# A change to a kernel

A Trainium2 kernel in raw Bass for eight cores. Each change is traced through the code before it is run; then its result is given, and at the end why.

## The inputs

From the reference program:

~~~python
kernel_name = 'mk_flamingo_gated_d4_seqx_r8_3bc8b9'
~~~

The reference program's inputs, by name, type and shape, before any split over the cores:

~~~text
x: float32 [16, 64, 512]
ctx_4096: float32 [16, 64, 512]
mask_1x1xSxS2_ff0: float32 [1, 1, 64, 64]
g_xattn: float32 [4]
g_ffn: float32 [4]
L0_xattn_Wq: float32 [512, 512]
L0_xattn_bq: float32 [512]
L0_xattn_Wk: float32 [512, 512]
L0_xattn_bk: float32 [512]
L0_xattn_Wv: float32 [512, 512]
L0_xattn_bv: float32 [512]
L0_ffn_router_w: float32 [8, 512]
L0_ffn_router_b: float32 [8]
L0_ffn_A: float32 [8, 16, 512]
L0_ffn_Bm: float32 [8, 512, 16]
L1_xattn_Wq: float32 [512, 512]
L1_xattn_Wk: float32 [512, 128]
L1_xattn_Wv: float32 [512, 128]
L1_xattn_Wo: float32 [512, 512]
L1_ffn_W: float32 [512, 512]
L1_ffn_bias: float32 [512]
L1_ffn_A: float32 [16, 16, 512]
L1_ffn_Bf: float32 [16, 512, 16]
L1_ffn_coeffs: float32 [16]
L1_ffn_scales: float32 [16]
L2_xattn_q_proj_w: float32 [4096, 512]
L2_xattn_k_proj_w: float32 [1024, 512]
L2_xattn_v_proj_w: float32 [1024, 512]
L2_xattn_o_proj_w: float32 [512, 4096]
L2_xattn_q_norm_w: float32 [128]
L2_xattn_k_norm_w: float32 [128]
L2_ffn_w_gate: float32 [1376, 512]
L2_ffn_w_up: float32 [1376, 512]
L2_ffn_w_down: float32 [512, 1376]
L3_xattn_Wq: float32 [1536, 512]
L3_xattn_Wk: float32 [384, 512]
L3_xattn_Wv: float32 [384, 512]
L3_xattn_Wo: float32 [512, 1536]
L3_ffn_w_gate_up: float32 [2752, 512]
L3_ffn_w_down: float32 [512, 1376]
~~~

## The kernel

This version passes the check below. Parts that the changes do not touch are left out, as marked.

~~~python
from contextlib import ExitStack
import numpy as np
import concourse.bass as bass
from concourse import mybir
F32 = mybir.dt.float32
F32R = mybir.dt.float32r
ALU = mybir.AluOpType
ACT = mybir.ActivationFunctionType
AX = mybir.AxisListType
CORES = 8
P = 128
B, S, D = 16, 64, 512
TOK = B * S
T = TOK // P
KC = D // P
HALF = TOK // 2
OWN_B = B // CORES
assert OWN_B * S == P and T == CORES
EPS = 1e-5
L0_H, L0_HD = 16, 32
HT = L0_H // 4
PAIRS = L0_H // 2
E_BUFS = 3
F0_E, F0_R, F0_SCALING = 8, 16, 8.0 / 16
F0_N = F0_E + P
# ... lines 26 to 28 left out
FF_CUTS = [(0, 512), (512, 512), (1024, FF - 1024)]
FF_BLOCKS = -(-FF // P)
REP = 4
L2_KV, L2_HD = 8, 128
L3_KV, L3_HD = 4, 96
L3_KVD = L3_KV * L3_HD
PIECE = 2048
# ... lines 36 to 42 stand in the diff
    gate_up = [(f"{m}{c}", i, KC * n) for c, (_, n) in enumerate(FF_CUTS) for i, m in enumerate("gu")]
    down = [(f"d{c}", 2, -(-n // P) * D) for c, (_, n) in enumerate(FF_CUTS)]
    return gate_up + down
FF_PIECES = ff_pieces()
FF_COLS = sum(n for _, _, n in FF_PIECES)
def plan_stream():
# ... lines 49 to 52 left out
    queue = pieces("l0v", "l1kv", "l2k0", "l2k1") + f2("g0", "u0", "g1", "g2") + pieces("f0", "l1q") + f2("u1", "d0", "d1")
# ... lines 54 to 58 left out
    return queue + pieces(*(f"f3{n}" for n, _, _ in FF_PIECES))
# ... lines 60 to 62 left out
def piece_size(name):
    sizes = {"l1kv": 2 * KC * P, "f0": KC * F0_N + D} | {f"l3kv{i}": KC * L3_KVD for i in range(2)}
    sizes |= {f"l3q{j}": KC * REP * L3_HD for j in range(L3_KV)} | {f"f3{n}": size for n, _, size in FF_PIECES}
    return sizes.get(name, PIECE)
CONST, CONST_COLS = {}, 0
for _n, _w in [("ident", P), ("swap", P), ("pair", P), ("ones", P), ("before", F0_E * F0_E), ("parity", 2)]:
# ... lines 69 to 78 stand in the diff
    parts = {}
    for name, shape in sizes.items():
        n = int(np.prod(shape))
        part = region[:, at:at + n]
        if len(shape) > 1:
# ... lines 84 to 88 left out
class Ring:
    def __init__(self, psum, banks, ready, drained):
        self.psum, self.banks, self.ready, self.drained = psum, banks, ready, drained
        self.at, self.n = {}, 0
    def fill(self, pe, key):
        n, depth = self.n, len(self.banks)
        self.at[key] = n
        self.n += 1
        if n >= depth:
            pe.wait_ge(self.drained[n % depth], n // depth)
        return self.psum[:, self.banks[n % depth], :]
    def filled(self, eng, key):
        n = self.at[key]
        eng.wait_ge(self.ready, n + 1)
        return self.psum[:, self.banks[n % len(self.banks)], :]
    def bank(self, key):
        return self.psum[:, self.banks[self.at[key] % len(self.banks)], :]
    def out(self, key):
        return self.drained[self.at[key] % len(self.banks)]
    def copied(self, eng, key):
        n, depth = self.at[key], len(self.banks)
        eng.wait_ge(self.drained[n % depth], n // depth + 1)
def build(nc, x_d, ctx_d, l0w_d, stream_d, f2_d, params_d, consts_d, out):
# ... lines 112 to 119 left out
    with ExitStack() as top:
        def sb(name, shape, dt=F32, scope=top):
            return scope.enter_context(nc.sbuf_tensor(name, shape, dt))
        def sem(name):
            return top.enter_context(nc.semaphore(name))
# ... lines 125 to 128 left out
        ctx_own = sb("ctx_own", [P, KC, P])
        consts = sb("consts", [P, CONST_COLS])
        params = sb("params", [P, PARAM_COLS])
# ... lines 132 to 140 left out
        er_w = sb("er_w", [P, 2])
        qk_norm = sb("qk_norm", [P, 1])
# ... lines 143 to 147 left out
        l0_mx = sb("l0_mx", [P, S])
        l0_mxb = sb("l0_mxb", [P, S])
# ... lines 150 to 160 left out
        m, _ = carve(area_ar, {"ctx_hi": (KC, TOK), "ctx_lo": (KC, TOK), "xa_hi": (KC, HALF), "xa_lo": (KC, HALF),
                               "wk_hi": (KC, D), "wk_lo": (KC, D), "wq_hi": (KC, D), "wq_lo": (KC, D)})
        ctx_hi, ctx_lo, xa_hi, xa_lo = m["ctx_hi"], m["ctx_lo"], m["xa_hi"], m["xa_lo"]
        wk_hi, wk_lo, wq_hi, wq_lo = m["wk_hi"], m["wk_lo"], m["wq_hi"], m["wq_lo"]
        m, b0 = carve(area_b, {"k": (HT, TOK), "q": (2, TOK), "e": (E_BUFS, 2, T, S), "own": (L0_H, S)})
        l0_k, l0_q, l0_e, l0_own = m["k"], m["q"], m["e"], m["own"]
        m, _ = carve(area_b, {"x": (T - 1, D)}, 14 * TOK)
        x_others = m["x"]
# ... lines 169 to 176 left out
        m, _ = carve(area_b, {"ctx": (KC, TOK), "wk": (KC, D), "wq": (KC, D)})
        ctx_in, wk_in, wq_in = m["ctx"], m["wk"], m["wq"]
# ... lines 179 to 181 left out
        l1, a1 = carve(area_a, {"k": (2, P), "vt": (P,), "v": (OWN_B, 4, 2 * L1_HD), "q": (L1_REP, P), "d": (4, 2 * L1_REP, S),
                                "pt": (4, L1_REP, P), "o": (L1_REP, P), "xa": (2, P), "y": (D,),
                                "mx": (4, 8), "sm": (4, 8), "rs": (4, 8)}, a0)
        f0, _ = carve(area_a, {"h": (P,), "logit": (F0_E,), "p": (F0_E,), "m": (1,), "beats": (F0_E, F0_E), "ties": (F0_E, F0_E),
                               "rank": (F0_E,), "w": (F0_E,), "hw": (P,), "t": (P,)}, a1)
        l0o, a1o = carve(area_a, {"v": (D,), "out": (D,)}, a1)
        assert a1o <= 12 * TOK
        l0_v, l0_out = l0o["v"], l0o["out"]
        l2, a5 = carve(area_a, {"q": (L2_KV, REP, P), "qs": (2, REP, L2_HD), "d": (2, REP, S), "pt": (2, 2, P), "o": (2, REP, P), "sq": (REP, L2_HD),
                                "ss": (L2_KV, REP), "rms": (L2_KV, REP), "rq": (L2_KV, REP), "mx": (2, REP), "sm": (2, REP), "rs": (2, REP)}, a0)
        ff, a2 = carve(area_a, {"e": (2, D), "h": (3, D), "t": (FF_BLOCKS, P)}, a0)
        m, a3 = carve(area_ar, {"hi": (FF_BLOCKS, P), "lo": (FF_BLOCKS, P), "x_hi": (KC, P), "x_lo": (KC, P)}, a2)
# ... lines 194 to 198 left out
        f2_w, f2_t = area_b, area_br
        def const(name):
            at, n = CONST[name]
            return consts[:, at:at + n]
# ... lines 203 to 209 stand in the diff
        wq_in_sem = [sem(f"wq_in{i}") for i in range(2)]
        ring_in = [sem(f"ring_in{i}") for i in range(SLOTS)]
        f2_in = [sem(f"f2_in{i}") for i in range(len(FF_PIECES))]
        wk_hi_done, wq_hi_done, ctx_hi_done = sem("wk_hi_done"), sem("wq_hi_done"), sem("ctx_hi_done")
        wk_ready, wq_ready, ctx_ready = sem("wk_ready"), sem("wq_ready"), sem("ctx_ready")
        exponent_ready, var_ready, rstd_ready, xn_ready, x_hi_done = (sem(n) for n in ("exponent_ready", "var_ready", "rstd_ready", "xn_ready", "x_hi_done"))
        tanh_ready, er_ready = sem("tanh_ready"), sem("er_ready")
        l0_first_ready, l0_m_ready, mx_ready, l0_exp, l0_added, l0_own_ready = (sem(n) for n in ("l0_first_ready", "l0_m_ready", "mx_ready", "l0_exp", "l0_added", "l0_own_ready"))
        l0_below_ready, l0_f_ready, l0_part_ready, l0_fs_ready, l0_p_ready = (sem(f"l0_{n}") for n in ("below_ready", "f_ready", "part_ready", "fs_ready", "p_ready"))
        pool_chain = sem("pool_chain")
        f0_shifted, f0_exp, f0_hw_ready = sem("f0_shifted"), sem("f0_exp"), sem("f0_hw_ready")
        v_zeroed, zeroed, zeros_read = sem("v_zeroed"), sem("zeroed"), sem("zeros_read")
        l2_k_meaned, l2_rk_ready, l2_ks_ready, qk_ready = (sem(n) for n in ("l2_k_meaned", "l2_rk_ready", "l2_ks_ready", "qk_ready"))
        l1_exp, l1_p_ready = sem("l1_exp"), sem("l1_p_ready")
        l2_squared, l2_meaned, l2_rq_ready, l2_shifted, l2_exp, l2_p_ready, l2_o_read = (sem(f"l2_{n}") for n in ("squared", "meaned", "rq_ready", "shifted", "exp", "p_ready", "o_read"))
        l3_xs_ready, l3_exp, l3_p_ready, l3_o_read = (sem(f"l3_{n}") for n in ("xs_ready", "exp", "p_ready", "o_read"))
        abs_ready, abs_row_ready, w_scaled = sem("abs_ready"), sem("abs_row_ready"), sem("w_scaled")
        rounded, f2_ready = sem("rounded"), sem("f2_ready")
        f2_x_hi, f2_h_hi, ff_d_read = sem("f2_x_hi"), sem("f2_h_hi"), sem("ff_d_read")
        dve_chain = sem("dve_chain")
        stored = sem("stored")
        gemm = Ring(psum, (0, 1), sem("gemm_ready"), [sem(f"gemm_drained{i}") for i in range(2)])
        turn = Ring(psum, (4, 5), sem("turn_ready"), [sem(f"turn_drained{i}") for i in range(2)])
        quad = Ring(psum, (2, 3, 6, 7), sem("quad_ready"), [sem(f"quad_drained{i}") for i in range(4)])
        last_read = {}
        f2_mats = [[i for i, (_, m, _) in enumerate(FF_PIECES) if m == k] for k in range(3)]
        def tile_rows(t):
            return X[:, :] if t == 0 else x_others[:, t - 1, :]
        def l0_xt(t):
# ... lines 239 to 245 stand in the diff
            n = i % SLOTS
            return ring[:, n, :] if n < RING else ring_more[:, n - RING, :]
        block = top.enter_context(nc.Block())
        @block.tensor
        def _(pe):
            ident, ones, swap, pair = (const(n) for n in ("ident", "ones", "swap", "pair"))
            def product(dst, terms, first=True, last=True):
                for n, (lhs, rhs) in enumerate(terms):
                    mm = nc.tensor.matmul(dst, lhs, rhs, start=first and n == 0, stop=last and n == len(terms) - 1)
                return mm
            def split_terms(a, b):
                return [(a[0], b[0]), (a[0], b[1]), (a[1], b[0])]
            def weights(name):
                i = piece_at[name]
                pe.wait_ge(ring_in[i % SLOTS], 16 * (i // SLOTS + 1))
                return slot(i)
            def read_by(name, ring_):
                last_read[piece_at[name]] = (ring_.ready, ring_.n)
# ... lines 264 to 267 left out
            def turn_x(i):
                for half in range(2):
# ... lines 270 to 272 left out
                    pe.wait_ge(xn_ready, T + 2 * (i - 1) + half + 1)
# ... lines 274 to 280 left out
            def l0_terms(hi, lo, w_hi, w_lo, kc, ht, half):
                w = tuple(a[:, kc, ht * P:(ht + 1) * P] for a in (w_hi, w_lo))
                x = tuple(a[:, kc, half * HALF:(half + 1) * HALF] for a in (hi, lo))
                return split_terms(w, x)
            pe.wait_ge(zeroed, 1)
            for _ in range(START_WARM):
                mm = nc.tensor.matmul(psum[:, turn.banks[0], :], xn[:, 0, 0:P], xn[:, 0, :], start=True, stop=True)
            mm.then_inc(zeros_read, 1)
            first = [(ht, half) for ht in range(2) for half in range(2)]
            dsts = [quad.fill(pe, ("l0k", *at)) for at in first]
            for kc in range(KC):
                pe.wait_ge(wk_ready, kc + 1)
                pe.wait_ge(ctx_ready, kc + 1)
                for dst, at in zip(dsts, first):
                    mm = product(dst, l0_terms(ctx_hi, ctx_lo, wk_hi, wk_lo, kc, *at), kc == 0, kc == KC - 1)
                    if kc == KC - 1:
                        mm.then_inc(quad.ready, 1)
            def l0_keys(ht, half):
                dst = gemm.fill(pe, ("l0k", ht, half))
                terms = [t for kc in range(KC) for t in l0_terms(ctx_hi, ctx_lo, wk_hi, wk_lo, kc, ht, half)]
                product(dst, terms).then_inc(gemm.ready, 1)
            def l0_turn(t):
                dst = turn.fill(pe, ("l0x", t))
                pe.wait_ge(xn_ready, t + 1)
# ... lines 305 to 321 stand in the diff
                    if t % 4 == 0:
                        (quad if ht < 2 else gemm).copied(pe, ("l0k", ht, t // 4))
                        gemm.copied(pe, ("l0q", ht, t // 4))
                    for r in range(4):
                        part = slice(32 * r, 32 * r + 32)
                        for b in range(2):
                            tok = slice(t * P + b * S, t * P + (b + 1) * S)
                            mm = nc.tensor.matmul(dst[r][b * S:(b + 1) * S, t * S:(t + 1) * S], l0_k[part, ht, tok], l0_q[part, ht % 2, tok],
# ... lines 330 to 370 stand in the diff
                p = PAIRS - 2 + r // 2
                e = l0_e[:, p % E_BUFS, r % 2, :, :].rearrange("p t q -> p (t q)")
                mm = nc.tensor.matmul(dst, pair, e, start=r == 0, stop=r == 3)
                if r == 2:
# ... lines 375 to 380 stand in the diff
                dst = ring_.fill(pe, key) if chunks[0] == 0 else ring_.bank(key)
                mm = product(dst, [(ctx_own[:, kc, :], w[:, kc * D:(kc + 1) * D]) for kc in chunks], chunks[0] == 0, chunks[-1] == KC - 1)
                if chunks[-1] == KC - 1:
                    mm.then_inc(ring_.ready, 1)
                    read_by(f"l2{m}{half}", ring_)
            def l2_swap(half):
                dst = gemm.fill(pe, ("l2vs", half))
                l2_v_ring(half).copied(pe, ("l2v", half))
                nc.tensor.matmul(dst, swap, l2_v[:, 4 * half:4 * half + 4, :].rearrange("p j d -> p (j d)"), start=True, stop=True).then_inc(gemm.ready, 1)
            def l2_turn_keys(half):
                dst = turn.fill(pe, ("l2kt", half))
                pe.wait_ge(l2_ks_ready, half + 1)
# ... lines 393 to 399 stand in the diff
                rows_h = slice(h % 4 * L0_HD, (h % 4 + 1) * L0_HD)
                pe.wait_ge(l0_p_ready, max(1, h // 4))
                for b in range(2):
                    part = slice(b * S, (b + 1) * S)
                    mm = nc.tensor.matmul(dst[b][rows_h, h // 4 * S:(h // 4 + 1) * S], l0_v[part, h * L0_HD:(h + 1) * L0_HD], l0_own[part, h, :],
# ... lines 405 to 429 stand in the diff
            w = weights("f0")
            dst = gemm.fill(pe, "f0y")
# ... lines 432 to 438 stand in the diff
            turned(2)
            for r in range(L1_REP):
                mm = product(dst[:, r * P:(r + 1) * P], [(w[:, kc * D + r * P:kc * D + (r + 1) * P], xT[:, kc, :]) for kc in range(KC)])
            mm.then_inc(gemm.ready, 1)
            read_by("l1q", gemm)
            dst = [quad.fill(pe, ("l1s", g)) for g in range(4)]
# ... lines 445 to 453 left out
            l2_rows(gemm, "v", 1)
# ... lines 455 to 477 left out
            product(dst, [(l1["o"][:, r, :], w[:, r * D:(r + 1) * D]) for r in range(L1_REP)]).then_inc(gemm.ready, 1)
# ... lines 479 to 490 left out
            product(dst, [(l1["xa"][:, c, :], w[:, KC * F1_ER + c * D:KC * F1_ER + (c + 1) * D]) for c in range(2)], first=False).then_inc(gemm.ready, 1)
# ... lines 492 to 506 left out
            def attention(layer, a, hd, groups, p_ready, o_read):
# ... lines 508 to 514 left out
                def scores(j):
# ... lines 516 to 526 left out
                for j in range(groups):
# ... lines 528 to 531 left out
                    product(dst[:, 0:n_q], [(xT[:, kc, :], w[:, kc * n_q:(kc + 1) * n_q]) for kc in range(KC)]).then_inc(quad.ready, 1)
# ... lines 533 to 575 left out
            def feed_forward(layer):
                split = layer == 2
                def matrix(name):
                    if split:
                        i, _, at, n, _ = f2_at[name]
# ... lines 581 to 586 left out
                def gate_up(c):
                    n = FF_CUTS[c][1]
                    for m in "gu":
# ... lines 590 to 592 left out
                        product(dst[:, 0:n], [(x[:, kc, :], w[:, kc * n:(kc + 1) * n]) for kc in range(KC) for x in xs]).then_inc(quad.ready, 1)
# ... lines 594 to 603 left out
                def down(c):
# ... lines 605 to 609 left out
                    last = c == len(FF_CUTS) - 1
# ... lines 611 to 643 left out
            l3_kv(0, (ctx_own, ctx_own))
# ... lines 645 to 648 left out
            for i in range(2):
                read_by(f"l3kv{i}", quad)
# ... lines 651 to 657 left out
            feed_forward(3)
        @block.sync
        def _(sp):
            for kc in range(KC):
# ... lines 662 to 676 stand in the diff
                    n = piece_size(name)
# ... lines 678 to 684 stand in the diff
                    if name == "g1":
                        sp.wait_ge(xn_ready, T)
                    if name == "u1":
                        sp.wait_ge(gemm.ready, gemm.at[("l0s", HT - 1, 3)] + 1)
                    if name == "u2":
                        sp.wait_ge(l0_p_ready, 3)
                    sp.dma_start(f2_w[:, at:at + n], f2_d[:, col:col + n]).then_inc(f2_in[i], 16)
            gemm.copied(sp, ("fy", 3))
            sp.dma_start(out, X[:, :]).then_inc(stored, 16)
            sp.wait_ge(stored, 16)
        @block.gpsimd
        def _(pool):
            nc.gpsimd.memset(minus_half[:, :], -0.5).then_inc(exponent_ready, 1)
            def rest(hi_done, ready, lo, src, hi):
                for kc in range(KC):
                    pool.wait_ge(hi_done, kc + 1)
                    nc.gpsimd.tensor_tensor(lo[:, kc, :], src[:, kc, :], hi[:, kc, :], ALU.subtract).then_inc(ready, 1)
            def root(i, at, n=1):
                pool.wait_ge(var_ready, i + 1)
                nc.gpsimd.tensor_tensor(ln_rstd[:, at:at + n], ln_ve[:, at:at + n], minus_half[:, 0:n], ALU.pow).then_inc(rstd_ready, 1)
            pool.wait_ge(exponent_ready, 1)
# ... lines 706 to 713 stand in the diff
                nonlocal adds
                adds += 1
                ins.then_inc(pool_chain, 1)
                pool.wait_ge(pool_chain, adds)
            def l0_total(ht):
# ... lines 719 to 725 left out
                link(nc.gpsimd.tensor_tensor(both, both, l0_add[:, 1, :, :], ALU.add))
                for n in (4, 2):
                    link(nc.gpsimd.tensor_tensor(both[:, 0:n, :], both[:, 0:n, :], both[:, n:2 * n, :], ALU.add))
# ... lines 729 to 735 left out
            def l2_key_norm(half):
                (gemm, quad)[half].copied(pool, ("l2k", half))
                nc.gpsimd.tensor_scalar(l2_kms[:, half, :], l2_kss[:, half, :], 1.0 / L2_HD, EPS, ALU.mult, ALU.add).then_inc(l2_k_meaned, 1)
# ... lines 739 to 742 left out
                nc.gpsimd.tensor_tensor(k, k, l2_rk[:, half, :].unsqueeze(2).to_broadcast([P, 4, L2_HD]), ALU.mult).then_inc(l2_ks_ready, 1)
# ... lines 744 to 748 left out
            for j in range(L2_KV):
                pool.wait_ge(l2_squared, j + 1)
                nc.gpsimd.tensor_scalar(l2["rms"][:, j, :], l2["ss"][:, j, :], 1.0 / L2_HD, EPS, ALU.mult, ALU.add).then_inc(l2_meaned, 1)
# ... lines 752 to 756 left out
        def _(act):
# ... lines 758 to 760 left out
            def evacuate(ring_, key, dst, src, function=ACT.Copy, **kw):
                copy(dst, src, function, **kw).then_inc(ring_.out(key), 1)
# ... lines 763 to 775 left out
            def l0_hi(t):
                src = turn.filled(act, ("l0x", t))
                if t == T // 2:
                    gemm.filled(act, ("l0k", HT - 1, 1))
                copy(l0_xt(t)[0], by_chunk(src)).then_inc(x_hi_done, 1)
            def l0_queries(ht, half):
                key = ("l0q", ht, half)
                src = gemm.filled(act, key)
                evacuate(gemm, key, l0_q[:, ht % 2, half * HALF:(half + 1) * HALF], src, ACT.Identity, bias=param("bq")[:, ht:ht + 1])
            def f2_abs(step):
                for name in F2_ABS.get(step, ()):
                    i, m, at, n, _ = f2_at[name]
# ... lines 788 to 793 left out
            def l0_first(ht):
                src = l0_score_ring(ht, 0).filled(act, ("l0s", ht, 0))
                if ht:
                    act.wait_ge(l0_m_ready, ht)
                copy(l0_acc.rearrange("p t q -> p (t q)"), src).then_inc(l0_first_ready, 1)
                l0_score_ring(ht, 3).filled(act, ("l0s", ht, 3))
                f2_abs(f"l0s{ht}")
# ... lines 801 to 807 stand in the diff
                    copy(e, e, ACT.Exp, scale=L0_HD ** -0.5).then_inc(l0_exp, 1)
            def l0_last_exps():
                ht = HT - 1
                for r in range(4):
                    l0_score_ring(ht, r).copied(act, ("l0s", ht, r))
# ... lines 813 to 837 stand in the diff
            l0_exps(0)
            l0_queries(2, 0)
# ... lines 840 to 847 stand in the diff
            evacuate(quad, "l0v", l0_v, quad.filled(act, "l0v"))
            act.wait_ge(l0_below_ready, 1)
            copy(l0_f[:, :, :], l0_f[:, :, :], ACT.Exp, scale=L0_HD ** -0.5).then_inc(l0_f_ready, 1)
            l0_last_exps()
            src = gemm.filled(act, "l1kv")
            for i in range(2):
                copy(l1["k"][:, i, :], src[:, 0:P], scale=const("parity")[:, i:i + 1])
            evacuate(gemm, "l1kv", l1["vt"], src[:, P:2 * P])
            def l2_keys(half):
                key = ("l2k", half)
                ring_ = (gemm, quad)[half]
                src = ring_.filled(act, key)
                if half:
                    gemm.copied(act, ("l2k", 0))
                for j in range(4):
                    copy(l2_sq[:, j, :], src[:, j * L2_HD:(j + 1) * L2_HD], ACT.Square, accum_out=l2_kss[:, half, j:j + 1])
                evacuate(ring_, key, l2_kr[:, half, :], src)
            def l2_rows(ring_, key, dst, half):
                evacuate(ring_, key, dst[:, 4 * half:4 * half + 4, :].rearrange("p j d -> p (j d)"), ring_.filled(act, key))
# ... lines 867 to 872 left out
            def l1_values():
# ... lines 874 to 876 left out
                for b in range(OWN_B):
                    for i in range(2):
                        part = slice(i * S, (i + 1) * S)
                        rows = (l1["vt"] if i == b else src[:, 0:P])[part, :].rearrange("p (g i d) -> p g i d", g=4, i=2)[:, :, i, :]
# ... lines 881 to 896 left out
            for g in range(4):
# ... lines 898 to 902 left out
                if g in (1, 2):
                    l2_rows(gemm, ("l2vs", g - 1), l2_vs, g - 1)
                    if g == 1:
                        act.wait_ge(qk_ready, 1)
# ... lines 907 to 913 left out
            act.wait_ge(er_ready, 1)
            copy(l1["xa"][:, 0, :], src[:, 0:P], scale=er_w[:, 0:1])
            evacuate(gemm, "f1a", l1["xa"][:, 1, :], src[:, P:2 * P], scale=er_w[:, 1:2])
            def f2_ternary(i):
                _, _, at, n, _ = f2_at[FF_PIECES[i][0]]
                act.wait_ge(rounded, i + 1)
                copy(f2_t[:, at:at + n], f2_w[:, at:at + n], bias=-MAGIC).then_inc(f2_ready, 1)
# ... lines 921 to 964 left out
            def feed_forward(layer):
# ... lines 966 to 973 left out
                def hidden(c):
                    src = turn.filled(act, ("h", layer, c))
                    dst = ff["hi"] if layer == 2 else ff["t"]
                    for rows, at, n in blocks(c):
                        first = (at - FF_CUTS[c][0] // P) * P
# ... lines 979 to 999 left out
            for half in range(2):
                src, chunks = ln_half(6, half), slice(2 * half, 2 * half + 2)
                evacuate(turn, ("ln", 6, half), xT[:, chunks, :], src)
            for half in range(2):
                src, chunks = xT[:, 2 * half:2 * half + 2, :], slice(2 * half, 2 * half + 2)
                turn.copied(act, ("ln", 6, half))
                copy(l3["xs"][:, chunks, 0:S], src[:, :, S:P])
                copy(l3["xs"][:, chunks, S:P], src[:, :, 0:S]).then_inc(l3_xs_ready, 1)
# ... lines 1008 to 1013 left out
        def _(dve):
            V = nc.vector
            steps = 0
# ... lines 1017 to 1020 left out
            def settle():
                dve.wait_ge(dve_chain, steps)
            def link(ins):
                mark(ins)
                settle()
# ... lines 1026 to 1031 left out
            def normalise(x, slot, t=0):
                V.tensor_scalar(xn[:, slot, :], x, ln_mv[:, t, 0:1], ln_rstd[:, t:t + 1], ALU.subtract, ALU.mult).then_inc(xn_ready, 1)
            def layer_norm(i):
                stats(X[:, :]).then_inc(var_ready, 1)
                inverse(T // 2 + i - 1)
                for half in range(2):
                    cols = slice(half * D // 2, (half + 1) * D // 2)
                    V.tensor_scalar(xn[:, 0, cols], X[:, cols], ln_mv[:, 0, 0:1], ln_rstd[:, 0:1], ALU.subtract, ALU.mult).then_inc(xn_ready, 1)
            def add_to_x(ring_, key, g):
                src = ring_.filled(dve, key)
                V.scalar_tensor_tensor(out=X[:, :], in0=src, scalar=g, in1=X[:, :], op0=ALU.mult, op1=ALU.add).then_inc(ring_.out(key), 1)
# ... lines 1043 to 1047 left out
            def l0_stats(t):
                if t % 4 == 0:
                    dve.wait_ge(x_in[t // 4], (2 - t // 4) * 16)
# ... lines 1051 to 1057 left out
            def l0_lo(t):
                key = ("l0x", t)
                src = turn.filled(dve, key).rearrange("p (k n) -> p k n", k=KC)
                hi, lo = l0_xt(t)
                dve.wait_ge(x_hi_done, t + 1)
                V.tensor_tensor(lo, src, hi, ALU.subtract).then_inc(turn.out(key), 1)
            def l0_keys(ht, half):
                key = ("l0k", ht, half)
                src = gemm.filled(dve, key)
                V.tensor_scalar(l0_k[:, ht, half * HALF:(half + 1) * HALF], src, param("bk")[:, ht:ht + 1], None, ALU.add).then_inc(gemm.out(key), 1)
            for t in range(4):
                l0_stats(t)
            inverse(0)
# ... lines 1071 to 1105 stand in the diff
                dve.wait_ge(l0_first_ready, ht + 1)
                for r in range(1, 4):
                    src = l0_score_ring(ht, r).filled(dve, ("l0s", ht, r)).rearrange("p (t q) -> p t q", t=T)
                    link(V.tensor_tensor(l0_acc, src, l0_acc, ALU.max))
                V.tensor_reduce(out=l0_m[:, ht, :], in_=l0_acc.rearrange("p t q -> p q t"), axis=AX.X, op=ALU.max).then_inc(l0_m_ready, 1)
                dve.wait_ge(l0_m_ready, ht + 1)
            def l0_shift(ht, m):
                for r in range(4):
                    key = ("l0s", ht, r)
# ... lines 1115 to 1117 left out
                    src = l0_score_ring(ht, r).bank(key).rearrange("p (t q) -> p t q", t=T)
                    ins = V.tensor_tensor(l0_e[:, p % E_BUFS, r % 2, :, :], src, m.unsqueeze(1).to_broadcast([P, T, S]), ALU.subtract)
                    ins.then_inc(l0_score_ring(ht, r).out(key), 1)
            for ht in range(HT - 1):
                l0_top(ht)
                l0_shift(ht, l0_m[:, ht, :])
                if ht:
                    link(V.tensor_tensor(l0_mx[:, :], l0_m[:, 0, :] if ht == 1 else l0_mx[:, :], l0_m[:, ht, :], ALU.max))
# ... lines 1126 to 1133 stand in the diff
            dve.wait_ge(l0_part_ready, HT - 1)
            V.tensor_tensor(l0_fs[:, :, :], l0_f[:, :, :], l0_part[:, :, :], ALU.mult).then_inc(l0_fs_ready, 1)
            e = l0_own[:, 0:4 * (HT - 1), :].rearrange("p (g r) q -> p g r q", r=4)
            mark(V.tensor_tensor(e, e, l0_f[:, :, :].unsqueeze(2).to_broadcast([P, HT - 1, 4, S]), ALU.mult))
            V.tensor_reduce(out=l0_red[:, :], in_=quad.filled(dve, "l0sum").rearrange("p (n q) -> p q n", n=8), axis=AX.X, op=ALU.add).then_inc(quad.out("l0sum"), 1)
            quad.copied(dve, "l0sum")
            link(V.reciprocal(l0_rs[:, :], l0_red[:, :]))
            dve.wait_ge(l0_exp, PAIRS - 2 + 4)
            last = (PAIRS - 2) % E_BUFS
            for h, n, e in ((0, 8, l0_own[:, 0:8, :]), (8, 4, l0_own[:, 8:12, :]), (12, 4, l0_e[:, last:last + 2, :, 0, :].rearrange("p b r q -> p (b r) q"))):
                V.tensor_tensor(l0_own[:, h:h + n, :], e, l0_rs[:, :].unsqueeze(1).to_broadcast([P, n, S]), ALU.mult).then_inc(l0_p_ready, 1)
            xv = X[:, :].rearrange("p (d h) -> p h d", h=L0_H)
            src = turn.filled(dve, "l0y").rearrange("p (h d) -> p h d", h=L0_H)
            V.scalar_tensor_tensor(out=xv, in0=src, scalar=tanh_g[:, 0:1], in1=xv, op0=ALU.mult, op1=ALU.add).then_inc(turn.out("l0y"), 1)
# ... lines 1148 to 1150 left out
            mark(V.tensor_tensor(f0["logit"], src[:, 0:F0_E], param("router_b"), ALU.add))
            V.tensor_copy(f0["h"], src[:, F0_E:F0_N]).then_inc(gemm.out("f0h"), 1)
# ... lines 1153 to 1169 left out
            V.tensor_tensor(f0["hw"].rearrange("p (e r) -> p e r", e=F0_E), f0["h"].rearrange("p (e r) -> p e r", e=F0_E),
                            f0["w"].unsqueeze(2).to_broadcast([P, F0_E, F0_R]), ALU.mult).then_inc(f0_hw_ready, 1)
            add_to_x(gemm, "f0y", gate[:, 0:1])
            layer_norm(2)
            def softmax_front(ring_, key, src, d, mx, n, keys):
                link(V.tensor_reduce(out=mx, in_=src, axis=AX.X, op=ALU.max))
                V.tensor_tensor(d, src, mx.unsqueeze(2).to_broadcast([P, n, keys]), ALU.subtract).then_inc(ring_.out(key), 1)
            def softmax_back(d, sm, rs, n, keys, ready):
                link(V.tensor_reduce(out=sm, in_=d, axis=AX.X, op=ALU.add))
                link(V.reciprocal(rs, sm))
                V.tensor_tensor(d, d, rs.unsqueeze(2).to_broadcast([P, n, keys]), ALU.mult).then_inc(ready, 1)
# ... lines 1181 to 1197 left out
            V.tensor_tensor(l1["y"], src, param("f1_bias"), ALU.add).then_inc(gemm.out("f1y"), 1)
# ... lines 1199 to 1203 left out
            def f2_scales():
                V.tensor_scalar(w_scale[:, :], turn.filled(dve, "abs")[:, 0:3], 1.0 / (FF * D), None, ALU.mult).then_inc(turn.out("abs"), 1)
# ... lines 1206 to 1211 left out
            def f2_round(i):
                _, m, at, n, _ = f2_at[FF_PIECES[i][0]]
# ... lines 1214 to 1216 left out
            def attention(layer, a, hd, groups, exp_done, p_ready):
                keys = S if layer == 2 else 2 * S
                def queries(j):
                    key = ("q", layer, j)
                    src = quad.filled(dve, key)[:, 0:REP * hd].rearrange("p (h d) -> p h d", h=REP)
                    if layer == 2:
                        rq = a["rq"][:, j, :]
                        dve.wait_ge(l2_rq_ready, j + 1)
                        V.tensor_tensor(a["qs"][:, j % 2, :, :], src, rq.unsqueeze(2).to_broadcast([P, REP, hd]), ALU.mult).then_inc(quad.out(key), 1)
                    else:
                        V.tensor_copy(a["qs"][:, j % 2, :, :], src).then_inc(quad.out(key), 1)
                def front(j):
# ... lines 1229 to 1231 left out
                    if layer == 2:
                        V.tensor_tensor(d, src, param("mask").unsqueeze(1).to_broadcast([P, REP, S]), ALU.add).then_inc(quad.out(key), 1)
# ... lines 1234 to 1259 left out
            def feed_forward(layer):
                by_act, other = ("u", "g") if layer == 2 else ("g", "u")
                def hidden(c):
# ... lines 1263 to 1265 left out
                    ins = V.tensor_tensor(ff["h"][:, c, 0:n], quad.filled(dve, key)[:, 0:n], ff["e"][:, c % 2, 0:n], ALU.mult)
                    ins.then_inc(quad.out(key), 1)
                def low(c):
# ... lines 1269 to 1272 left out
                    for i in range(-(-n // P)):
                        rows, blk = min(P, n - i * P), at // P + i
                        ins = V.tensor_tensor(ff["lo"][0:rows, blk, :], src[0:rows, i * P:(i + 1) * P], ff["hi"][0:rows, blk, :], ALU.subtract)
# ... lines 1276 to 1287 left out
            for half in range(2):
                key, chunks = ("ln", 5, half), slice(2 * half, 2 * half + 2)
                src = turn.filled(dve, key)[:, 0:D // 2].rearrange("p (k n) -> p k n", n=P)
                dve.wait_ge(f2_x_hi, half + 1)
                V.tensor_tensor(ff["x_lo"][:, chunks, :], src, ff["x_hi"][:, chunks, :], ALU.subtract).then_inc(turn.out(key), 1)
# ... lines 1293 to 1309 left out
    for c, (at, n) in enumerate(FF_CUTS):
# ... lines 1311 to 1313 left out
def lay_out(inputs):
# ... lines 1315 to 1346 left out
    params = np.zeros((P, PARAM_COLS), np.float32)
# ... lines 1348 to 1354 left out
        at, n = PARAM[name]
# ... lines 1356 to 1360 left out
    consts = np.zeros((P, CONST_COLS), np.float32)
    for name, a in tables.items():
        at, n = CONST[name]
# ... lines 1364 to 1371 left out
def kernel(**inputs):
# ... lines 1373 to 1376 left out
    ins = [nc.dram_tensor(n, a.shape, mybir.dt.from_np(a.dtype), kind="ExternalInput").ap() for n, a in maps[0].items()]
# ... lines 1378 to 1381 left out
~~~

## The check

Each version is built for the chip and then run in the instruction-level simulator with its race detector on. The run must end, and the outputs must be finite and agree with the reference within bounds. A version can fail by a data race, a semaphore race, a deadlock, NaN or inf, wrong values, a read of memory that it has not written, or a refusal by the build. The simulator fills memory that was never written with NaN and refuses most reads of bytes that still belong to an earlier tile.

## Change 1, to the kernel above

~~~diff
--- before.py
+++ after.py
@@ -36,7 +36,7 @@
 RING, RING_MORE = 4, 2
 SLOTS = RING + RING_MORE
 START_WARM = 4
-LN_WARM = {1: 0, 2: 1, 3: 5, 4: 4, 5: 4, 6: 3, 7: 4}
+LN_WARM = {1: 0, 2: 0, 3: 5, 4: 4, 5: 4, 6: 3, 7: 4}
 SOFTMAX_WARM = {2: (5, 1), 3: (2, 1)}
 MAGIC = 1.5 * 2.0 ** 23
 def ff_pieces():
@@ -69,10 +69,11 @@
     CONST[_n] = (CONST_COLS, _w)
     CONST_COLS += _w
 PARAM, PARAM_COLS = {}, 0
-for _n, _w in [("bv", D), ("f1_bias", D), ("mask", S), ("router_b", F0_E), ("gates", 8), ("bq", KC), ("bk", KC),
-               ("q_norm", 1), ("k_norm", 1), ("coeffs", 2), ("scales", 2)]:
+for _n, _w in [("bq", KC), ("bk", KC), ("router_b", F0_E), ("gates", 8), ("q_norm", 1), ("k_norm", 1), ("coeffs", 2), ("scales", 2),
+               ("mask", S), ("bv", D), ("f1_bias", D)]:
     PARAM[_n] = (PARAM_COLS, _w)
     PARAM_COLS += _w
+PARAM_FIRST = PARAM["mask"][0]
 def halves(layer):
     return 2 if layer == 2 else 1
 def carve(region, sizes, at=0):
@@ -203,7 +204,7 @@
         def param(name):
             at, n = PARAM[name]
             return params[:, at:at + n]
-        consts_in, params_in, own_in = sem("consts_in"), sem("params_in"), sem("own_in")
+        ident_in, consts_in, params_in, more_params_in, own_in = (sem(n) for n in ("ident_in", "consts_in", "params_in", "more_params_in", "own_in"))
         x_in = [sem(f"x_in{i}") for i in range(2)]
         ctx_in_sem = [sem(f"ctx_in{i}") for i in range(KC)]
         wk_in_sem = [sem(f"wk_in{i}") for i in range(KC)]
@@ -239,7 +240,7 @@
             hi, lo = (xa_hi, xa_lo) if t < T // 2 else (ctx_hi, ctx_lo)
             return tuple(a[:, :, t * P:(t + 1) * P] for a in (hi, lo))
         def l0_score_ring(ht, r):
-            return quad if ht < HT - 1 else (turn, turn, gemm, gemm)[r]
+            return ((quad,) * 4, (quad,) * 4, (turn, turn, quad, quad), (quad, quad, gemm, gemm))[ht][r]
         def l2_v_ring(half):
             return (quad, gemm)[half]
         def slot(i):
@@ -305,17 +306,18 @@
                 for kc in range(KC):
                     mm = nc.tensor.transpose(dst[:, kc * P:(kc + 1) * P], xn[:, t % 2, kc * P:(kc + 1) * P], ident)
                 mm.then_inc(turn.ready, 1)
-            def l0_queries(ht, half, chunks=range(KC)):
+            def l0_queries(ht, half):
                 for t in range(half * T // 2, (half + 1) * T // 2):
                     turn.copied(pe, ("l0x", t))
                 pe.wait_ge(wq_ready, KC)
-                key = ("l0q", ht, half)
-                dst = gemm.fill(pe, key) if chunks[0] == 0 else gemm.bank(key)
+                dst = gemm.fill(pe, ("l0q", ht, half))
                 hi, lo = (ctx_hi, ctx_lo) if half else (xa_hi, xa_lo)
-                terms = [t for kc in chunks for t in l0_terms(hi, lo, wq_hi, wq_lo, kc, ht, half)]
-                mm = product(dst, terms, chunks[0] == 0, chunks[-1] == KC - 1)
-                if chunks[-1] == KC - 1:
-                    mm.then_inc(gemm.ready, 1)
+                terms = [t for kc in range(KC) for t in l0_terms(hi, lo, wq_hi, wq_lo, kc, ht, half)]
+                for n, (lhs, rhs) in enumerate(terms):
+                    mm = nc.tensor.matmul(dst, lhs, rhs, start=n == 0, stop=n == len(terms) - 1)
+                    if n == len(terms) - 1:
+                        mm.then_inc(gemm.ready, 1)
+                    yield n
             def l0_scores(ht):
                 dst = [l0_score_ring(ht, r).fill(pe, ("l0s", ht, r)) for r in range(4)]
                 for t in range(T):
@@ -330,41 +332,51 @@
                                                   start=True, stop=True)
                         if t == T - 1:
                             mm.then_inc(l0_score_ring(ht, r).ready, 1)
-            pe.wait_ge(consts_in, 16)
+                    yield t
+            def steps(work, n=None):
+                for _ in range(len(range(3 * KC)) if n is None else n):
+                    next(work, None)
+            def scores_among(scores, queries, tiles):
+                for _ in range(T // tiles):
+                    steps(queries, 1)
+                    steps(scores, tiles)
+                steps(queries)
+                steps(scores)
+            l0_keys(2, 0)
+            pe.wait_ge(ident_in, 16)
             l0_turn(0)
             l0_turn(1)
-            for n, (ht, half) in enumerate([(2, 0), (2, 1), (3, 0), (3, 1)]):
-                l0_keys(ht, half)
-                l0_turn(2 + n)
-            l0_queries(0, 0)
+            l0_keys(2, 1)
+            l0_turn(2)
+            l0_keys(3, 0)
+            l0_turn(3)
+            l0_keys(3, 1)
+            l0_turn(4)
+            l0_turn(5)
+            steps(l0_queries(0, 0))
             l0_turn(6)
-            l0_queries(1, 0)
             l0_turn(7)
-            l0_queries(0, 1)
-            l0_scores(0)
-            l0_queries(1, 1)
-            l0_queries(2, 0)
-            l0_scores(1)
-            l0_queries(2, 1)
-            l0_queries(3, 0, range(0, 2))
-            l0_scores(2)
-            l0_queries(3, 0, range(2, KC))
-            l0_queries(3, 1)
-            l0_scores(3)
+            steps(l0_queries(1, 0))
+            steps(l0_queries(0, 1))
+            scores_among(l0_scores(0), l0_queries(1, 1), 1)
+            steps(l0_queries(2, 0))
+            scores_among(l0_scores(1), l0_queries(2, 1), 1)
+            steps(l0_queries(3, 0))
+            last_queries = l0_queries(3, 1)
+            steps(last_queries, 3)
+            scores_among(l0_scores(2), last_queries, 2)
+            steps(l0_scores(3))
+            pe.wait_ge(consts_in, 16)
             w = weights("l0v")
             pe.wait_ge(own_in, 16)
-            pe.wait_ge(params_in, 16)
+            pe.wait_ge(more_params_in, 16)
             dst = quad.fill(pe, "l0v")
-            product(dst, [(ctx_own[:, kc, :], w[:, kc * D:(kc + 1) * D]) for kc in range(KC)] + [(ident, param("bv"))]).then_inc(quad.ready, 1)
+            product(dst, [(ctx_own[:, kc, :], w[:, kc * D:(kc + 1) * D]) for kc in range(2)], last=False)
+            swapped = gemm.fill(pe, "l0ms")
+            pe.wait_ge(mx_ready, 1)
+            nc.tensor.matmul(swapped[:, 0:S], swap, l0_mx[:, :], start=True, stop=True).then_inc(gemm.ready, 1)
+            product(dst, [(ctx_own[:, kc, :], w[:, kc * D:(kc + 1) * D]) for kc in range(2, KC)] + [(ident, param("bv"))], first=False).then_inc(quad.ready, 1)
             read_by("l0v", quad)
-            dst = quad.fill(pe, "l0ms")
-            pe.wait_ge(mx_ready, 1)
-            nc.tensor.matmul(dst[:, 0:S], swap, l0_mx[:, :], start=True, stop=True).then_inc(quad.ready, 1)
-            w = weights("l1kv")
-            dst = gemm.fill(pe, "l1kv")
-            product(dst[:, 0:P], [(w[:, kc * P:(kc + 1) * P], ctx_own[:, kc, :]) for kc in range(KC)])
-            product(dst[:, P:2 * P], [(ctx_own[:, kc, :], w[:, (KC + kc) * P:(KC + kc + 1) * P]) for kc in range(KC)]).then_inc(gemm.ready, 1)
-            read_by("l1kv", gemm)
             dst = quad.fill(pe, "l0sum")
             for r in range(4):
                 pe.wait_ge(l0_exp, PAIRS - 2 + r + 1)
@@ -375,6 +387,11 @@
                     pe.wait_ge(l0_fs_ready, 1)
                     nc.tensor.matmul(dst[:, 0:(HT - 1) * S], pair, l0_fs[:, :, :].rearrange("p g q -> p (g q)"), start=False, stop=False)
             mm.then_inc(quad.ready, 1)
+            w = weights("l1kv")
+            dst = gemm.fill(pe, "l1kv")
+            product(dst[:, 0:P], [(w[:, kc * P:(kc + 1) * P], ctx_own[:, kc, :]) for kc in range(KC)])
+            product(dst[:, P:2 * P], [(ctx_own[:, kc, :], w[:, (KC + kc) * P:(KC + kc + 1) * P]) for kc in range(KC)]).then_inc(gemm.ready, 1)
+            read_by("l1kv", gemm)
             def l2_rows(ring_, m, half, chunks=range(KC)):
                 w = weights(f"l2{m}{half}")
                 key = ("l2" + m, half)
@@ -393,7 +410,6 @@
                 for j in range(4):
                     mm = nc.tensor.transpose(dst[:, j * P:(j + 1) * P], l2_kr[:, half, j * L2_HD:(j + 1) * L2_HD], ident)
                 mm.then_inc(turn.ready, 1)
-            l2_rows(gemm, "k", 0, range(0, 2))
             dst = [quad.fill(pe, ("l0o", b)) for b in range(2)]
             quad.copied(pe, "l0v")
             for h in range(L0_H):
@@ -405,25 +421,25 @@
                                           start=True, stop=True)
                     if h == L0_H - 1:
                         mm.then_inc(quad.ready, 1)
-            l2_rows(gemm, "k", 0, range(2, 3))
+            l2_rows(gemm, "k", 0, range(0, 1))
             dst = turn.fill(pe, "l0y")
             for b in range(2):
                 quad.copied(pe, ("l0o", b))
             for i in range(4):
                 mm = nc.tensor.transpose(dst[:, i * P:(i + 1) * P], l0_out[:, i * P:(i + 1) * P], ident)
             mm.then_inc(turn.ready, 1)
-            l2_rows(gemm, "k", 0, range(3, KC))
-            l2_rows(quad, "k", 1, range(0, 2))
+            l2_rows(gemm, "k", 0, range(1, KC))
             dst = gemm.fill(pe, "l1vs")
             gemm.copied(pe, "l1kv")
             nc.tensor.matmul(dst[:, 0:P], swap, l1["vt"], start=True, stop=True).then_inc(gemm.ready, 1)
+            l2_rows(quad, "k", 1, range(0, 1))
             turn_x(1)
             w = weights("f0")
             dst = gemm.fill(pe, "f0h")
             turned(1)
             product(dst[:, 0:F0_N], [(xT[:, kc, :], w[:, kc * F0_N:(kc + 1) * F0_N]) for kc in range(KC)]).then_inc(gemm.ready, 1)
-            l2_rows(quad, "k", 1, range(2, KC))
-            l2_rows(quad, "v", 0, range(0, 2))
+            l2_rows(quad, "k", 1, range(1, KC))
+            l2_rows(quad, "v", 0, range(0, 1))
             dst = turn.fill(pe, "f0t")
             pe.wait_ge(f0_hw_ready, 1)
             nc.tensor.transpose(dst[:, 0:P], f0["hw"], ident).then_inc(turn.ready, 1)
@@ -432,7 +448,7 @@
             turn.copied(pe, "f0t")
             nc.tensor.matmul(dst, f0["t"], w[:, KC * F0_N:KC * F0_N + D], start=True, stop=True).then_inc(gemm.ready, 1)
             read_by("f0", gemm)
-            l2_rows(quad, "v", 0, range(2, KC))
+            l2_rows(quad, "v", 0, range(1, KC))
             turn_x(2)
             w = weights("l1q")
             dst = gemm.fill(pe, "l1q")
@@ -662,15 +678,17 @@
                 sp.dma_start(wk_in[:, kc, :], l0w_d[0, :, kc * D:(kc + 1) * D]).then_inc(wk_in_sem[kc], 16)
                 sp.dma_start(ctx_in[:, kc, :], ctx_d[kc]).then_inc(ctx_in_sem[kc], 16)
             rows = x_d.rearrange("(t p) d -> p t d", p=P)
+            sp.dma_start(consts[:, 0:P], consts_d[:, 0:P]).then_inc(ident_in, 16)
+            sp.dma_start(params[:, 0:PARAM_FIRST], params_d[:, 0:PARAM_FIRST]).then_inc(params_in, 16)
             sp.dma_start(X[:, :], rows[:, 0, :]).then_inc(x_in[0], 16)
             sp.dma_start(x_others[:, 0:3, :], rows[:, 1:4, :]).then_inc(x_in[0], 16)
-            sp.dma_start(consts[:, :], consts_d).then_inc(consts_in, 16)
-            sp.dma_start(params[:, :], params_d).then_inc(params_in, 16)
-            sp.dma_start(x_others[:, 3:7, :], rows[:, 4:8, :]).then_inc(x_in[1], 16)
             for i in range(2):
                 cols = slice(2 * i, 2 * i + 2)
                 sp.dma_start(wq_in[:, cols, :], l0w_d[1, :, 2 * i * D:2 * (i + 1) * D].rearrange("p (k n) -> p k n", k=2)).then_inc(wq_in_sem[i], 16)
+            sp.dma_start(x_others[:, 3:7, :], rows[:, 4:8, :]).then_inc(x_in[1], 16)
             sp.dma_start(ctx_own[:, :, :], ctx_d.rearrange("k p n -> p k n")[:, :, 0:P]).then_inc(own_in, 16)
+            sp.dma_start(consts[:, P:], consts_d[:, P:]).then_inc(consts_in, 16)
+            sp.dma_start(params[:, PARAM_FIRST:], params_d[:, PARAM_FIRST:]).then_inc(more_params_in, 16)
             for kind, name in queue:
                 if kind == "ring":
                     i = piece_at[name]
@@ -678,7 +696,7 @@
                     if i >= SLOTS:
                         sp.wait_ge(*last_read[i - SLOTS])
                     elif i >= RING:
-                        sp.wait_ge(gemm.ready, gemm.at[("l0q", HT - 1, 1)] + 1)
+                        sp.wait_ge(gemm.ready, gemm.at[("l0s", HT - 1, 3)] + 1)
                     sp.dma_start(slot(i)[:, 0:n], stream_d[i, :, 0:n]).then_inc(ring_in[i % SLOTS], 16)
                 else:
                     i, _, at, n, col = f2_at[name]
@@ -706,8 +724,8 @@
             rest(wk_hi_done, wk_ready, wk_lo, wk_in, wk_hi)
             root(0, 0, 2)
             root(1, 2, 2)
+            rest(wq_hi_done, wq_ready, wq_lo, wq_in, wq_hi)
             root(2, 4, 2)
-            rest(wq_hi_done, wq_ready, wq_lo, wq_in, wq_hi)
             root(3, 6, 2)
             adds = 0
             def link(ins):
@@ -801,7 +819,7 @@
             def l0_exps(ht):
                 for p in (2 * ht, 2 * ht + 1):
                     for r in (2 * p, 2 * p + 1):
-                        quad.copied(act, ("l0s", ht, r - 4 * ht))
+                        l0_score_ring(ht, r - 4 * ht).copied(act, ("l0s", ht, r - 4 * ht))
                     e = l0_e[:, p % E_BUFS, :, :, :]
                     copy(l0_own[:, 2 * p:2 * p + 2, :], e[:, :, 0, :], ACT.Exp, scale=L0_HD ** -0.5).then_inc(l0_own_ready, 1)
                     act.wait_ge(l0_own_ready, p + 1)
@@ -813,25 +831,30 @@
                     e = l0_e[:, (2 * ht + r // 2) % E_BUFS, r % 2, :, :]
                     copy(e, e, ACT.Exp, scale=L0_HD ** -0.5).then_inc(l0_exp, 1)
             act.wait_ge(exponent_ready, 1)
+            def l0_keys(ring_, ht, half):
+                key = ("l0k", ht, half)
+                evacuate(ring_, key, l0_k[:, ht, half * HALF:(half + 1) * HALF], ring_.filled(act, key), ACT.Identity, bias=param("bk")[:, ht:ht + 1])
+            act.wait_ge(params_in, 16)
+            l0_keys(quad, 0, 0)
+            l0_keys(quad, 0, 1)
             l0_hi(0)
             l0_hi(1)
-            l0_hi(2)
-            l0_hi(3)
             for kc in range(KC):
                 act.wait_ge(wq_in_sem[kc // 2], 16)
                 copy(wq_hi[:, kc, :], wq_in[:, kc, :]).then_inc(wq_hi_done, 1)
-            act.wait_ge(params_in, 16)
+            l0_hi(2)
+            l0_keys(quad, 1, 0)
+            l0_keys(quad, 1, 1)
+            l0_hi(3)
             copy(tanh_g[:, :], param("gates"), ACT.Tanh).then_inc(tanh_ready, 1)
-            for ht in range(2):
-                for half in range(2):
-                    key = ("l0k", ht, half)
-                    evacuate(quad, key, l0_k[:, ht, half * HALF:(half + 1) * HALF], quad.filled(act, key), ACT.Identity, bias=param("bk")[:, ht:ht + 1])
+            l0_keys(gemm, 3, 0)
+            l0_keys(gemm, 3, 1)
             l0_hi(4)
             l0_hi(5)
             l0_queries(0, 0)
             l0_hi(6)
+            l0_hi(7)
             l0_queries(1, 0)
-            l0_hi(7)
             l0_queries(0, 1)
             l0_first(0)
             l0_queries(1, 1)
@@ -840,8 +863,8 @@
             l0_first(1)
             l0_queries(2, 1)
             l0_exps(1)
+            l0_queries(3, 0)
             l0_first(2)
-            l0_queries(3, 0)
             l0_queries(3, 1)
             l0_exps(2)
             l0_first(3)
@@ -1071,35 +1094,33 @@
             dve.wait_ge(zeros_read, 1)
             l0_norm(0)
             l0_norm(1)
-            dve.wait_ge(params_in, 16)
-            V.tensor_tensor(er_w[:, :], param("coeffs"), param("scales"), ALU.mult).then_inc(er_ready, 1)
-            link(V.tensor_tensor(qk_norm[:, :], param("q_norm"), param("k_norm"), ALU.mult))
-            V.tensor_scalar(qk_norm[:, :], qk_norm[:, :], L2_HD ** -0.5, None, ALU.mult).then_inc(qk_ready, 1)
             inverse(1)
             l0_norm(2)
+            l0_lo(0)
             l0_norm(3)
-            l0_lo(0)
             l0_lo(1)
+            l0_keys(2, 0)
             l0_stats(4)
             l0_stats(5)
-            l0_keys(2, 0)
             l0_lo(2)
+            l0_keys(2, 1)
             inverse(2)
             l0_norm(4)
-            l0_keys(2, 1)
             l0_lo(3)
             l0_norm(5)
             l0_stats(6)
             l0_stats(7)
-            l0_keys(3, 0)
+            l0_lo(4)
             inverse(3)
-            l0_keys(3, 1)
-            l0_lo(4)
             l0_norm(6)
             l0_lo(5)
             l0_norm(7)
             l0_lo(6)
             l0_lo(7)
+            dve.wait_ge(params_in, 16)
+            V.tensor_tensor(er_w[:, :], param("coeffs"), param("scales"), ALU.mult).then_inc(er_ready, 1)
+            link(V.tensor_tensor(qk_norm[:, :], param("q_norm"), param("k_norm"), ALU.mult))
+            V.tensor_scalar(qk_norm[:, :], qk_norm[:, :], L2_HD ** -0.5, None, ALU.mult).then_inc(qk_ready, 1)
             dve.wait_ge(tanh_ready, 1)
             mark(V.tensor_scalar(gate[:, 0:1], tanh_g[:, 4:5], F0_SCALING, None, ALU.mult))
             def l0_top(ht):
@@ -1126,8 +1147,8 @@
             l0_top(HT - 1)
             V.tensor_tensor(l0_mx[:, :], l0_mx[:, :], l0_m[:, HT - 1, :], ALU.max).then_inc(mx_ready, 1)
             dve.wait_ge(mx_ready, 1)
-            V.tensor_tensor(l0_mxb[:, :], quad.filled(dve, "l0ms")[:, 0:S], l0_mx[:, :], ALU.max).then_inc(quad.out("l0ms"), 1)
-            quad.copied(dve, "l0ms")
+            V.tensor_tensor(l0_mxb[:, :], gemm.filled(dve, "l0ms")[:, 0:S], l0_mx[:, :], ALU.max).then_inc(gemm.out("l0ms"), 1)
+            gemm.copied(dve, "l0ms")
             V.tensor_tensor(l0_f[:, :, :], l0_m[:, 0:HT - 1, :], l0_mxb[:, :].unsqueeze(1).to_broadcast([P, HT - 1, S]), ALU.subtract).then_inc(l0_below_ready, 1)
             l0_shift(HT - 1, l0_mxb[:, :])
             dve.wait_ge(l0_f_ready, 1)
~~~

### Trace

1. The diff in order.
- `LN_WARM[2]` goes from 1 to 0: warm-up matmuls only.
- `PARAM` is reordered, with `PARAM_FIRST` at `mask`. There are new semaphores `ident_in` and `more_params_in`.
- `l0_score_ring`: head tile 2 uses (turn, turn, quad, quad), tile 3 uses (quad, quad, gemm, gemm).
- `l0_queries` and `l0_scores` become generators, driven by `steps` and `scores_among`.
- PE order: the keys, turns, queries and scores are reshuffled. `"l0ms"` moves from quad to gemm, inside the `l0v` product. `l1kv` moves behind `l0sum`, and the l2 chunks are regrouped.
- SP: consts and params are split into two DMAs each, wq goes before x[1], and the ring_more wait is now on `("l0s", 3, 3)`.
- Pool: the wq `rest` goes ahead of `root(2)`.
- ACT: new `l0_keys`, also for gemm (3,0) and (3,1), with `params_in` waited early.
- DVE: `er_w` and `qk_norm` move after `l0_lo(7)`, `l0_keys(3, *)` is dropped, and `l0ms` is read from gemm.

2. Split params. With the new order, bq, bk, router_b, gates, q_norm, k_norm, coeffs and scales lie below `PARAM_FIRST`; mask, bv and f1_bias lie above. PE reads `param("bv")` after `pe.wait_ge(more_params_in, 16)`. ACT reads bk, gates and bq after `act.wait_ge(params_in, 16)`.
Does DVE read bk too early? `l0_keys(2, 0)` now precedes DVE's own params wait. Ahead of it stands `l0_lo(0)` with `dve.wait_ge(x_hi_done, t + 1)`. That increment comes from ACT's `l0_hi(0)`, issued after ACT's params wait. The chain DMA, ACT, DVE orders the read.

3. Split consts. Columns 0 to P hold `ident`, the first entry. The transposes follow `pe.wait_ge(ident_in, 16)`. `swap` and `pair` are first used after `pe.wait_ge(consts_in, 16)`. ACT's `parity` read follows `gemm.filled(act, "l1kv")`, which PE signals after that wait.

4. Generators. `l0_queries` yields 12 times, and `then_inc` sits before the last yield, so `steps(queries)` with 12 `next` calls completes one. `l0_scores` yields 8 times; its extra `next` calls return None. `scores_among(scores(0), q(1,1), 1)` makes 8 trips of one query matmul and one tile, then 4 more query matmuls. For ht 2: 3 steps first, 4 trips of 1 plus 2 tiles, then 5 more: 12 and 8. The query accumulation is in a gemm bank and the scores are in quad or turn banks, so no start flag clears the other's bits.

5. `l0_q` has two slots. `q(2,0)` overwrites slot 0 that scores(0) read, but its gemm.ready increment follows scores(0) on PE. The Trainium skill's TensorE page says matmuls complete in program order, so the increment implies those reads are finished. `q(3,0)` follows scores(1), and `q(3,1)` writes slot 1 while scores(2) reads slot 0.

6. Early gemm indices: k20=0, k21=1, k30=2, k31=3, q00=4, q10=5, q01=6, q11=7, q20=8, q21=9, q30=10, q31=11.
Does the early part stall? k30 needs drained[0]>=1, from DVE `l0_keys(2, 0)`. k31 needs drained[1]>=1, from DVE `l0_keys(2, 1)`, which is behind `l0_lo(2)`. That needs ACT `l0_hi(2)`, which waits only for turn2 and the wq copies. q00 needs drained[0]>=2, from ACT `l0_keys(gemm, 3, 0)`. DVE `inverse(2)` waits for Pool past the wq `rest`, fed by ACT before `l0_hi(2)`. All of this moves.
`l0_hi(4)` overwrites ctx_hi only after ACT has waited for k31.

7. Scores and their banks. Quad: k 0-3, s0 4-7, s1 8-11, s2 r2 and r3 at 12 and 13, s3 r0 and r1 at 14 and 15. Turn: l0x 0-7, s2 r0 and r1 at 8 and 9. Gemm: s3 r2=12 (bank 0), s3 r3=13 (bank 1). Gemm 12 needs drained[0]>=6, where n=10 (q30) supplies the sixth; ACT evacuates q30 before `l0_first(2)`. Gemm 13 needs q31, evacuated after `l0_first(2)`, which waits only for scores(2). Both are reached.

8. Now `swapped = gemm.fill(pe, "l0ms")`. Here n=14 and depth=2, so `pe.wait_ge(self.drained[0], 7)`. The increments of drained[0] come from n=0,2,4,6,8,10,12, exactly seven, so the last must be n=12, which is `("l0s", 3, 2)`.
Who drains that key? `l0_shift`: `ins.then_inc(l0_score_ring(ht, r).out(key), 1)` with ht=3, r=2. ACT's `l0_first(3)` increments `l0_first_ready`, and `l0_top` goes through `mark` or `l0_m_ready`, not drained.
Where is that shift on DVE? After `V.tensor_tensor(l0_mxb[:, :], gemm.filled(dve, "l0ms")[:, 0:S], ...)`, which waits gemm.ready>=15. `l0_shift(HT - 1, l0_mxb[:, :])` comes later and needs `l0_mxb` besides.
PE's fifteenth gemm.ready increment is the swap matmul behind the fill wait. So PE waits for DVE's shift, and DVE waits for PE's swap matmul.

9. Can anything break that cycle? Before the change `l0ms` filled quad while s3 used turn and gemm, so no such overlap existed. Now both gemm banks hold live s3 scores. Drained[0] stays at 6. DVE's queue is in order, and the shift cannot pass the `l0_mxb` instruction. ACT then stops in `l0_last_exps`, at `copied` for s3 keys, and has no gemm drain on hand before it. The `quad.fill(pe, "l0v")` ahead, n=16, needs drained[0]>=4, where n=12 of quad is s2 r2, shifted by `l0_shift(2)`; that one passes.

10. The rest, briefly. SP's ring_more wait on `("l0s", 3, 3)` is met before the stop. `l1kv` would be gemm 15 behind `l0sum`, never reached. The l2 regrouping lies beyond the stop too. The body of ring_more's carve is left out and does not bear on the cycle.

11. Weighing. The reads most suspect as a race, bk on DVE and the late consts, are ordered by the chains in steps 2 and 3, and no earlier race shows in the printed lines. The wait of step 8 is unsatisfiable on every schedule: PE at drained[0]>=7 for `l0ms`, DVE at gemm.ready>=15. The forecast is a deadlock between PE and DVE.

Verdict before the run: it deadlocks (chance of passing: 2 in 100).

### Result

The version deadlocked.

~~~text
DeadlockException: Deadlock detected!
simulate(): machine quiescent with 35 timeline(s) still parked — deadlock:
  core 0 I-1748: parked on SemWait { wait: SyncWait { sync_type: semaphore, id: 196, ant_name: Some("quad_ready"), wait_mode: sem_ge_imm, wait_value: Some(17), wait_reg: None }, receive_overhead_ns: 0 }
  core 0 I-1903: parked on SemWait { wait: SyncWait { sync_type: semaphore, id: 139, ant_name: Some("var_ready"), wait_mode: sem_ge_imm, wait_value: Some(5), wait_reg: None }, receive_overhead_ns: 35 }
  core 0 I-2091: parked on SemWait { wait: SyncWait { sync_type: semaphore, id: 196, ant_name: Some("quad_ready"), wait_mode: sem_ge_imm, wait_value: Some(17), wait_reg: None }, receive_overhead_ns: 8 }
[cut]
~~~

## Trying a fix

Step 8 found this fault. `quad_ready` at 17 belongs to `l0v`, whose last product is queued behind `gemm.fill(pe, "l0ms")`; that fill needs the drain by `l0_shift(3)`, which itself needs `l0ms`. `var_ready` at 5 is the later layer norm waiting behind the same stop. The quad ring has drained banks.

~~~diff
--- before.py
+++ after.py
@@ -371,9 +371,9 @@
             pe.wait_ge(own_in, 16)
             pe.wait_ge(more_params_in, 16)
+            swapped = quad.fill(pe, "l0ms")
             dst = quad.fill(pe, "l0v")
             product(dst, [(ctx_own[:, kc, :], w[:, kc * D:(kc + 1) * D]) for kc in range(2)], last=False)
-            swapped = gemm.fill(pe, "l0ms")
             pe.wait_ge(mx_ready, 1)
-            nc.tensor.matmul(swapped[:, 0:S], swap, l0_mx[:, :], start=True, stop=True).then_inc(gemm.ready, 1)
+            nc.tensor.matmul(swapped[:, 0:S], swap, l0_mx[:, :], start=True, stop=True).then_inc(quad.ready, 1)
             product(dst, [(ctx_own[:, kc, :], w[:, kc * D:(kc + 1) * D]) for kc in range(2, KC)] + [(ident, param("bv"))], first=False).then_inc(quad.ready, 1)
             read_by("l0v", quad)
@@ -1148,6 +1148,6 @@
             V.tensor_tensor(l0_mx[:, :], l0_mx[:, :], l0_m[:, HT - 1, :], ALU.max).then_inc(mx_ready, 1)
             dve.wait_ge(mx_ready, 1)
-            V.tensor_tensor(l0_mxb[:, :], gemm.filled(dve, "l0ms")[:, 0:S], l0_mx[:, :], ALU.max).then_inc(gemm.out("l0ms"), 1)
-            gemm.copied(dve, "l0ms")
+            V.tensor_tensor(l0_mxb[:, :], quad.filled(dve, "l0ms")[:, 0:S], l0_mx[:, :], ALU.max).then_inc(quad.out("l0ms"), 1)
+            quad.copied(dve, "l0ms")
             V.tensor_tensor(l0_f[:, :, :], l0_m[:, 0:HT - 1, :], l0_mxb[:, :].unsqueeze(1).to_broadcast([P, HT - 1, S]), ALU.subtract).then_inc(l0_below_ready, 1)
             l0_shift(HT - 1, l0_mxb[:, :])
~~~

In quad, `l0ms` is fill 16 and `l0v` fill 17; they need only the drains of the head tile 2 scores, made by `l0_shift(2)`. `l0ms` is filled first because its matmul raises `quad.ready` first, to 17, and `l0v` follows with 18. They use different banks, so the interleaved sum survives. `l0sum` stays fill 18, and `l1kv` becomes gemm 14. The remaining risk is a fault behind the stop, in the regrouped l2 chunks or left-out lines. Chance of passing: 86 in 100.

The patched version passed the check.

The pass confirms that moving `l0ms` to quad, filled ahead of `l0v`, ends the deadlock, and that no second fault lay behind the stop in the simulator; the patched version was not run on a chip. It cures the fault. It gives up the move of `l0ms` to gemm, but keeps the matmul inside the `l0v` product. The `l0v` fill now also waits for the drain of `("l0s", 2, 3)`. One number above needs care: in change 1 without the patch `l0sum` is quad fill 17, and the patch moves it to 18, the number that it has in the kernel before the change.

## Why change 1 failed

The rule comes from `Ring.fill`: key n of a ring with `depth` banks waits until key n - depth has been drained. That drain must not depend, through data or through an engine's queue order, on the new fill's result or on any other work that PE issues behind the fill's wait. Here key n - depth is `("l0s", 3, 2)`, and its drain takes `l0_mxb`, which is computed from `l0ms`. Before the change `l0ms` stood in quad while tile 3's scores stood in turn and gemm, so the fill needed only a drain of `l0_shift(2)`. The code decides the case: a chip's semaphore waits would hang too (not run).

The trace in hindsight. Step 8 decided it, and both of its counts recount correctly; steps 7, 9 and 10 agree on the banks. Two side claims are false. Step 9, "ACT then stops in `l0_last_exps`": ACT stops earlier, at `quad.filled(act, "l0v")`, because `l0v`'s final product is behind the fill. Step 7, "which waits only for scores(2)": `l0_first(2)` also has `act.wait_ge(l0_m_ready, ht)`, value 2; it is met, so the conclusion stands. The printed waits lie downstream of the cycle, and its own two waits are not among them; the counts in the code and the pass of the patched version settle it. That pass also supports the closings on the split params, the `ctx_hi` overwrite and the generators, in the simulator. The trace named no second fault.

To carry over. When a ring key is moved to another ring, find which earlier key must drain its bank, and check that this drain does not depend, by data or by queue order, on the result of the new fill or on anything queued behind it on the filling engine.
